# A change to a kernel

A Trainium2 kernel in raw Bass. Each change is traced through the code before it is run; then its result is given, and at the end why.

## The inputs

From the reference program:

~~~python
kernel_name = 'mk_lm_tower_d1_tok_ids1024_r4_a6d61a'
~~~

The reference program's inputs, by name, type and shape:

~~~text
x: int32 [8, 256]
L0_tok_emb: float32 [8000, 256]
L0_tok_pos_emb: float32 [1024, 256]
L0_tok_A_diag: float32 [4, 64]
L0_tok_B: float32 [4, 256, 64]
L0_tok_C: float32 [4, 64, 256]
L0_tok_D: float32 [4, 256, 256]
L0_tok_w1: float32 [4, 256, 1024]
L0_tok_b1: float32 [4, 1024]
L0_tok_w2: float32 [4, 1024, 256]
L0_tok_b2: float32 [4, 256]
L0_tok_ln1_s: float32 [4, 256]
L0_tok_ln1_b: float32 [4, 256]
L0_tok_ln2_s: float32 [4, 256]
L0_tok_ln2_b: float32 [4, 256]
L0_tok_lnf_s: float32 [256]
L0_tok_lnf_b: float32 [256]
L0_attn_Wq: float32 [256, 256]
L0_attn_Wk: float32 [256, 256]
L0_attn_Wv: float32 [256, 256]
L0_attn_Wo: float32 [256, 256]
L0_attn_gamma: float32 [16]
L0_ffn_wqkv: float32 [2, 256, 1536]
L0_ffn_q_scale: float32 [2, 64]
L0_ffn_k_scale: float32 [2, 64]
L0_ffn_wo: float32 [2, 512, 256]
L0_ffn_ln_g: float32 [2, 256]
L0_ffn_ln_b: float32 [2, 256]
L0_ffn_w1: float32 [2, 256, 1364]
L0_ffn_b1: float32 [2, 1364]
L0_ffn_w2: float32 [2, 682, 256]
L0_ffn_b2: float32 [2, 256]
~~~

## The kernel

This version passes the check below. Parts that the changes do not touch are left out, as marked.

~~~python
import concourse.bass as bass
from concourse import mybir
from contextlib import ExitStack
import numpy as np
F32 = mybir.dt.float32
F32R = mybir.dt.float32r
I32 = mybir.dt.int32
U32 = mybir.dt.uint32
ALU = mybir.AluOpType
ACT = mybir.ActivationFunctionType
AX = mybir.AxisListType
ds = bass.ds
P = 128
# ... lines 14 to 16 left out
NG = NT // GT
D = 256
DC = D // P
EPS = 1e-5
def reach(eng, sem, value, sem2=None, value2=None):
    if not isinstance(value, int):
        value = eng.to_reg(value)
    if sem2 is not None and not isinstance(value2, int):
# ... lines 25 to 32 left out
def tower_phase(nc, sems, X, dram, raw, wa):
    L, S, F = 4, 64, 1024
    FC = F // P
    V = dram["L0_tok_emb"].shape[0]
    STEPS = NG
# ... lines 38 to 40 left out
    with ExitStack() as ctx:
        def sb(name, shape, dt=F32):
            return ctx.enter_context(nc.sbuf_tensor("t_" + name, shape, dt))
        def sem(name):
            sems.append(nc.alloc_semaphore("t_" + name))
            return sems[-1]
# ... lines 47 to 92 left out
        def bank(name, n=1):
            return ctx.enter_context(nc.psum_tensor("t_" + name, [P, n, 512], F32))
# ... lines 95 to 117 left out
        pf_free = sem("pf_free")
        u_full, scanned, hs_hi_done, hs_twin, hs_split = sem("u_full"), sem("scanned"), sem("hs_hi_done"), sem("hs_twin"), sem("hs_split")
# ... lines 120 to 126 stand in the diff
            return range(GT * g, GT * g + GT)
        def front_parts(eng, l):
            eng.tensor_copy(b_cat[:, :, 0:S], raw_b[:, :, :])
            eng.tensor_copy(c_hi[:, :], raw_c[:, :])
            eng.tensor_tensor(c_top[:, :], raw_c[:, :], top[:, :], ALU.mult)
            eng.tensor_copy(d_hi[:, :, :], raw_d[:, :, :]).then_inc(front_hi, 1)
            eng.wait_ge(front_hi, l + 1)
            eng.tensor_tensor(b_cat[:, :, S:2 * S], raw_b[:, :, :], b_cat[:, :, 0:S].bitcast(F32), ALU.subtract)
            eng.tensor_tensor(c_cat[:, :], raw_c[:, :], c_top[:, :].bitcast(F32), ALU.subtract)
            eng.tensor_tensor(d_lo[:, :, :], raw_d[:, :, :], d_hi[:, :, :].bitcast(F32), ALU.subtract).then_inc(front_split, 1)
        def num(l, g):
            return l * STEPS + g
        def after(l, g, k):
            return (l + (g + k) // STEPS, (g + k) % STEPS)
        def sync(sp, early):
            sp.dma_start(ids[:, :], dram["x"].rearrange("s (t p) -> p (s t)", p=P)).then_inc(s_ids, 16)
            for l in range(L):
# ... lines 144 to 159 left out
                if l == 0:
                    sp.dma_start(b2_all[:, :], dram["L0_tok_b2"].rearrange("(a l) d -> a (l d)", a=1).broadcast_to([P, L * D])).then_inc(s_b2, 16)
                    sp.wait_ge(s_gather[NG - 1], 16 * GT)
                    for i, name in enumerate(("L0_attn_Wq", "L0_attn_Wk")):
                        sp.dma_start(raw_w[:, :, D * i:D * i + D], dram[name].rearrange("(c p) n -> p c n", p=P)).then_inc(wa_raw, 16)
                    wv = dram["L0_attn_Wv"].rearrange("(c p) (o y j d) -> c o y p j d", p=P, y=2, j=4, d=16)
                    for c in range(DC):
                        raw_v = raw_w[:, c, 2 * D:3 * D].rearrange("p (o j y d) -> p o y j d", j=4, y=2, d=16)
                        for o in range(2):
                            for y in range(2):
                                sp.dma_start(raw_v[:, o, y, :, :], wv[c, o, y]).then_inc(wa_raw, 16)
                    wo = dram["L0_attn_Wo"].rearrange("(o y j d) n -> y j d o n", y=2, j=4, d=16)
                    for y in range(2):
                        for j in range(4):
                            sp.dma_start(raw_o[32 * j + 16 * y:32 * j + 16 * y + 16, :, :], wo[y, j]).then_inc(wa_raw, 16)
            early()
        def tensor(pe, early):
# ... lines 177 to 257 left out
            def step(l, g, front, early=None):
                nx = after(l, g, 1)
                hidden(l, g, 0)
                hidden(l, g, 1)
                if front:
                    transposes(0, *nx)
                for j in range(2, FC):
                    hidden(l, g, j)
                    if front and j == 3:
                        state_in(*nx)
                    if front and j == 4:
                        state_out(*nx)
                    if front and j == FC - 1:
                        transposes(1, *nx)
                    if early:
                        early(j)
                    output(l, g, j - 2)
                output(l, g, FC - 2)
                output(l, g, FC - 1)
                if early:
                    pe.wait_ge(pf_free, num(l, g) * FC + FC + 2)
                    early(FC)
# ... lines 280 to 306 left out
        def scalar(act, early):
# ... lines 308 to 316 left out
            def state_hi(l, g):
                act.wait_ge(scanned, num(l, g) + 2)
                act.activation(hs_hi[:, :], hs[:, :], ACT.Copy).then_inc(hs_hi_done, 1)
                act.activation(hs_cat[0:S, :], hs[0:S, :], ACT.Copy).then_inc(hs_twin, 1)
            def gelu(l, g, j):
# ... lines 322 to 327 left out
                act.activation(g_hi[:, j % 4, :], gf[:, j % 2, :], ACT.Copy).then_inc(g_hi_done, 1)
            def take_ln(l, count):
                act.activation(ln_cur[:, :, :], ln_all[:, :, ds(l * DC, DC)], ACT.Copy).then_inc(cur_ready, 1)
                act.wait_ge(cur_ready, count)
            def take_fb(l, count):
                act.activation(fb_cur[:, :], fb_all[:, ds(l * FC, FC)], ACT.Copy).then_inc(cur_ready, 1)
                act.wait_ge(cur_ready, count)
            def w1_hi_part(l, j, used):
# ... lines 336 to 338 left out
                act.activation(w1_hi[:, :, j * P:(j + 1) * P], raw_1[:, :, j * P:(j + 1) * P], ACT.Copy).then_inc(w1_h, 1)
            def w2_hi_part(l, j, used):
# ... lines 341 to 343 left out
                act.activation(w2_hi[:, j, :], raw_2[:, j, :], ACT.Copy).then_inc(w2_h, 1)
            def step(l, g, front, early=None):
                nx = after(l, g, 1)
                n = num(l, g) * FC
                prep = front and g == STEPS - 1
                if g == 0:
                    act.wait_ge(pf_free, n + 2)
                    take_fb(l, l * 2 + 2)
                if prep:
                    act.wait_ge(nf_done[1], num(l, g) * DC + DC + 1)
                    take_ln(l + 1, l * 2 + 3)
                for j in range(FC):
                    gelu(l, g, j)
                    if front and j == 1:
# ... lines 358 to 364 stand in the diff
                        if j >= 3:
                            w2_hi_part(l + 1, j - 3, n + 4 + j - 2)
                if front:
                    spread(1, *nx)
# ... lines 369 to 376 stand in the diff
                s, b = (ln_cur[:, 2 * k + i, 0:1] for i in range(2))
                act.activation(nf[k][:, 0, :], ps_t[:, 0, :], ACT.Identity, bias=b, scale=s)
                act.activation(nh[k][:, 0, :], ps_t[:, 0, :], ACT.Identity, bias=b, scale=s).then_inc(nf_done[k], 1)
            for k, name in enumerate(("L0_tok_ln1_s", "L0_tok_ln1_b", "L0_tok_ln2_s", "L0_tok_ln2_b")):
                act.dma_start(vec[k * L * DC:(k + 1) * L * DC, :], dram[name].rearrange("l (c p) -> (l c) p", p=P)).then_inc(s_vec, 16)
# ... lines 382 to 388 left out
            act.activation(ln_cur[:, :, :], ps_o[:, 0, 0:NLN].rearrange("p (k m) -> p k m", k=4)[:, :, 0:DC], ACT.Copy).then_inc(cur_ready, 1)
            act.activation(ln_all[:, :, :], ps_o[:, 0, 0:NLN].rearrange("p (k m) -> p k m", k=4), ACT.Copy).then_inc(vec_read, 1)
            act.activation(fb_all[:, :], ps_o[:, 0, NLN:NLN + NFB], ACT.Copy).then_inc(vec_read, 1)
# ... lines 392 to 398 left out
            spread_half(1)
            act.wait_ge(vec_read, 2)
# ... lines 401 to 408 stand in the diff
                return X[:, GT * g:GT * g + GT, :]
            def stats(k, l, g):
# ... lines 411 to 424 left out
            def norm(k, l, g):
# ... lines 426 to 428 left out
                for t in range(GT):
                    ins = dve.tensor_scalar(xn[k][:, t, :], X[:, GT * g + t, :], mv[k][:, t, 0:1], rs[k][:, t:t + 1],
                                            ALU.subtract, ALU.mult)
                ins.then_inc(xn_ready[k], 1)
            def spread_lo(k, l, g):
                n = num(l, g)
                for c in range(DC):
                    dve.wait_ge(nf_done[k], n * DC + c + 2)
                    dve.tensor_tensor(nl[k][:, c, :], nf[k][:, c, :], nh[k][:, c, :].bitcast(F32),
                                      ALU.subtract).then_inc(n_split[k], 1)
            def scan(l, g):
                n = num(l, g)
                dve.wait_ge(u_full, n + 1)
                dve.tensor_tensor_scan(hs[:, :], decay[:, :], ps_u[:, 0, :], 0.0, ALU.mult, ALU.add).then_inc(scanned, 1)
            def state_lo(l, g):
                n = num(l, g)
                dve.wait_ge(hs_hi_done, n + 1)
                dve.tensor_tensor(hs_cat[S:2 * S, :], hs[0:S, :], hs_hi[0:S, :].bitcast(F32), ALU.subtract).then_inc(hs_split, 1)
# ... lines 447 to 453 left out
            def gelu_lo(l, g, j):
                n = num(l, g) * FC + j
                dve.wait_ge(g_hi_done, n + 1)
                dve.tensor_tensor(g_lo[:, j % 4, :], gf[:, j % 2, :], g_hi[:, j % 4, :].bitcast(F32),
                                  ALU.subtract).then_inc(g_split, 1)
# ... lines 459 to 466 left out
            def set_decay(l, count):
                dve.tensor_scalar(decay[:, :], keep[:, :], a_all[:, ds(l, 1)], None, ALU.mult).then_inc(s_decay, 1)
                dve.wait_ge(s_decay, count)
            def step(l, g, front, ahead):
# ... lines 471 to 518 left out
            dve.tensor_scalar(idm[:, :], ids[:, :], 0.0, float(V), ALU.is_lt, ALU.mult).then_inc(s_idm, 1)
# ... lines 520 to 555 left out
            def spread_first(k):
# ... lines 557 to 560 left out
                dve.tensor_scalar(nh[k][:, 1, :], ps_t[:, 1, :], s, b, ALU.mult, ALU.add).then_inc(nf_done[k], 1)
                dve.wait_ge(nf_done[k], DC + 1)
                for c in range(DC):
                    dve.tensor_tensor(nl[k][:, c, :], nf[k][:, c, :], nh[k][:, c, :].bitcast(F32), ALU.subtract).then_inc(n_split[k], 1)
# ... lines 565 to 591 left out
            for g in range(STEPS):
                step(L - 1, g, g < STEPS - 1, g < STEPS - 2)
        def gpsimd(pool, early):
# ... lines 595 to 602 left out
            def split_front(l):
                pool.wait_ge(raw_front, l * 64 + 64)
                reach(pool, y_full, l * STEPS)
                front_parts(pool, l)
            def w1_lo_part(l, j):
                pool.wait_ge(w1_h, l * FC + j + 1)
                col = slice(j * P, (j + 1) * P)
                pool.tensor_tensor(w1_lo[:, :, col], raw_1[:, :, col], w1_hi[:, :, col].bitcast(F32), ALU.subtract).then_inc(w1_split, 1)
            def w2_lo_part(l, j):
                pool.wait_ge(w2_h, l * FC + j + 1)
                pool.tensor_tensor(w2_lo[:, j, :], raw_2[:, j, :], w2_hi[:, j, :].bitcast(F32), ALU.subtract).then_inc(w2_split, 1)
            def step(l, g, front, ahead):
                nx, n2 = after(l, g, 1), after(l, g, 2)
                prep = front and g == STEPS - 1
                if prep:
                    for j in range(4):
                        w1_lo_part(l + 1, j)
                if front and g == STEPS - 2 and ahead:
                    split_front(l + 1)
                if not ahead:
                    early(g, 0)
                if front:
                    rstd(1, *nx)
                    add_bias(*nx)
                if ahead:
                    rstd(0, *n2)
                else:
                    early(g, 1)
                if prep:
                    for j in range(4, FC):
# ... lines 633 to 642 stand in the diff
            pool.wait_ge(s_ident, 1)
            pool.affine_select(out=ident[:, :], in_=ident[:, :], compare_op=ALU.not_equal, fill=1.0, base=0,
# ... lines 645 to 665 left out
            with pool.Fori(0, L - 1) as l:
                for g in range(STEPS):
                    step(l, g, True, True)
            for g in range(STEPS):
                step(L - 1, g, g < STEPS - 1, g < STEPS - 2)
        return (sync, tensor, scalar, vector, gpsimd), dict(front=front_split, w1=w1_split, w2=w2_split, wa=wa_l, layers=L, chunks=FC)
def attention_phase(nc, sems, X, dram, wa, out, raw, qkv, tower):
    H, HD = 16, 16
    ROW = 64
# ... lines 675 to 678 left out
    ST = 2
    STOK = ST * P
    SCORES = 3 * P
    BANKS = 4
    SLOTS = 8
# ... lines 684 to 686 left out
    PARTS = 8
    with ExitStack() as ctx:
        def sb(name, shape, dt=F32):
            return ctx.enter_context(nc.sbuf_tensor("a_" + name, shape, dt))
        def sem(name):
            sems.append(nc.alloc_semaphore("a_" + name))
            return sems[-1]
# ... lines 694 to 697 left out
        gsc = sb("gsc", [P, H])
# ... lines 699 to 703 left out
        rs = [sb(f"rs{k}", [P, ST]) for k in range(2)]
        xn = [sb(f"xn{k}", [P, ST, D]) for k in range(2)]
# ... lines 706 to 713 stand in the diff
        dist = sb("dist", [P, BANKS, SCORES])
        e = sb("e", [P, SLOTS, SCORES])
# ... lines 716 to 718 left out
        ps = ctx.enter_context(nc.psum_tensor("a_ps", [P, 8, 512], F32))
        s_vec, s_ident, s_gsc, s_half, s_pad = (sem(x) for x in ("vec", "ident", "gsc", "half", "pad"))
        s_stored = [sem(f"stored{g}") for g in range(NG - 1)]
        s_qkv, qkv_h, qkv_l = sem("qkv"), sem("qkv_h"), sem("qkv_l")
# ... lines 723 to 729 stand in the diff
        ot_h, ot_split, y_full, y_added = sem("ot_h"), sem("ot_split"), sem("y_full"), sem("y_added")
        PART = 3072 // PARTS
        def qkv_part(w, k):
# ... lines 733 to 738 stand in the diff
            return 0 <= s < M
        def opening_loads(sp):
            sp.wait_ge(tower["front"], tower["layers"])
            sp.dma_start(fs[:, :], dram["L0_tok_lnf_s"].rearrange("(a d) -> a d", a=1).broadcast_to([P, D])).then_inc(s_vec, 16)
            sp.dma_start(fb[:, :], dram["L0_tok_lnf_b"].rearrange("(a d) -> a d", a=1).broadcast_to([P, D])).then_inc(s_vec, 16)
            sp.dma_start(gam[:, :], dram["L0_attn_gamma"].rearrange("(a d) -> a d", a=1).broadcast_to([P, H])).then_inc(s_vec, 16)
# ... lines 745 to 751 left out
        def tensor(pe):
            def turn_x(s, b):
                pe.wait_ge(xn_ready[1], s + 1)
                for c in range(DC):
                    for t in range(ST):
                        mm = pe.transpose(ps[:, b, c * STOK + t * P:c * STOK + (t + 1) * P], xn[1][:, t, c * P:(c + 1) * P], ident[:, :])
                mm.then_inc(t_full, 1)
            def project(t, dst, lo, hi, full):
                tok = slice(t * P, (t + 1) * P)
                for c in range(DC):
                    pe.matmul(dst, nh[:, c, tok], w_hi[:, c, lo:hi], start=(c == 0), stop=False)
                    pe.matmul(dst, nh[:, c, tok], w_lo[:, c, lo:hi], start=False, stop=False)
                    mm = pe.matmul(dst, nl[:, c, tok], w_hi[:, c, lo:hi], start=False, stop=(c == DC - 1))
                mm.then_inc(full, 1)
            def project_qk(s, t, b):
                project(t, ps[:, 2 * b, :], 0, 2 * D, qk_full)
            def project_v(s, t, b):
                project(t, ps[:, 2 * b, 0:D], 2 * D, 3 * D, v_full)
            def first_values():
                for t in range(ST):
                    tok = slice(t * P, (t + 1) * P)
                    dst = ps[:, 1, t * D:(t + 1) * D]
# ... lines 774 to 776 left out
                        pe.matmul(dst, nh[:, c, tok], w_lo[:, c, cols], start=False, stop=False, skip_group_check=True)
                        mm = pe.matmul(dst, nl[:, c, tok], w_hi[:, c, cols], start=False, stop=(t == ST - 1 and c == DC - 1), skip_group_check=True)
# ... lines 779 to 785 stand in the diff
                mm.then_inc(ks_full if i else qs_full, 1)
            def distances(s, c, b):
# ... lines 788 to 793 left out
                for x in range(2):
                    rows = slice(ROW * x, ROW * x + ROW)
                    pe.matmul(ps[:, 2 * b + x, 0:2 * P], kt[rows, c, t1:t1 + P], qt[rows, c, t0:t0 + 2 * P], start=True, stop=True)
                for x in range(2):
                    rows = slice(ROW * x, ROW * x + ROW)
                    mm = pe.matmul(ps[:, 2 * b + x, 2 * P:3 * P], kt[rows, c, t0:t0 + P], qt[rows, c, t0:t0 + P], start=True, stop=True)
                mm.then_inc(d_full, 1)
            def values(s, q, b):
                if q == 0:
                    pe.wait_ge(v_done, 2 * s + 2)
# ... lines 804 to 806 left out
                for late in range(2):
                    for j in range(QUAD):
                        h = QUAD * q + j
                        slot = h % SLOTS
                        dst = ps[32 * j:32 * j + 32, 2 * b + o, 0:STOK]
# ... lines 812 to 817 left out
            def project_out(s, b):
                pe.wait_ge(ot_split, 2 * s + 2)
                for t in range(ST):
                    dst = ps[:, 2 * b, t * D:(t + 1) * D]
# ... lines 822 to 827 left out
            def half(h, turn_first=None):
                a, b, c, d = h, h - 1, h - 2, h - 3
                if real(b):
                    if real(c):
                        pe.wait_ge(relu_done, 8 * c + 2)
# ... lines 833 to 840 left out
                if real(a):
                    if real(b):
                        pe.wait_ge(v_done, 2 * b + 1)
                    turn_x(a, 6)
                if real(c):
                    if real(b):
                        pe.wait_ge(qk_read, 2 * b + 1)
                    else:
                        pe.wait_ge(relu_done, 8 * d + 8)
                    distances(c, 2, 0)
                if real(b):
                    pe.wait_ge(v_done, 2 * b + 2)
                    turn(b, 0, 0, 2)
                if real(c):
                    if real(b):
                        pe.wait_ge(qk_read, 2 * b + 2)
# ... lines 857 to 859 left out
                if real(b):
                    if real(c):
                        pe.wait_ge(relu_done, 8 * c + 3)
                    else:
                        pe.wait_ge(qk_read, 2 * b + 1)
# ... lines 865 to 867 left out
                if real(c):
                    if real(a):
                        pe.wait_ge(n_split, a + 1)
                    elif real(b):
                        pe.wait_ge(v_done, 2 * b + 1)
                    else:
                        pe.wait_ge(relu_done, 8 * c + 2)
                    distances(c, 4, 3)
                if real(b):
                    if real(c):
                        pe.wait_ge(relu_done, 8 * c + 4)
                    else:
                        pe.wait_ge(qk_read, 2 * b + 2)
                    turn(b, 1, 1, 1)
                if real(c):
                    if real(b):
                        pe.wait_ge(kt_done[0], b + 1)
                    else:
                        pe.wait_ge(relu_done, 8 * c + 3)
# ... lines 887 to 892 left out
                    pe.wait_ge(relu_done, 8 * c + 5)
                    distances(c, 6, 3)
                    values(c, 1, 2)
                    pe.wait_ge(relu_done, 8 * c + 6)
                    distances(c, 7, 0)
                if real(d):
                    if real(b):
                        pe.wait_ge(kt_done[1], b + 1)
                    elif real(c):
                        pe.wait_ge(relu_done, 8 * c + 4)
# ... lines 903 to 905 left out
                if real(b):
                    if real(c):
                        pe.wait_ge(relu_done, 8 * c + 7)
# ... lines 909 to 915 left out
                if real(a):
                    if real(c):
                        pe.wait_ge(relu_done, 8 * c + 8)
# ... lines 919 to 922 left out
                if real(b):
                    pe.wait_ge(relu_done, 8 * b + 1)
# ... lines 925 to 950 left out
            def first():
                pe.wait_ge(s_pad, 2)
                pe.wait_ge(v_done, 2)
                pe.wait_ge(qk_read, 1)
# ... lines 955 to 957 left out
                pe.wait_ge(qk_read, 2)
# ... lines 959 to 963 left out
                pe.wait_ge(relu_done, 1)
# ... lines 965 to 968 left out
        def scalar(act):
            def spread(s, b):
                act.wait_ge(t_full, s + 1)
                if s:
                    act.wait_ge(v_full, 2 * s)
                act.activation(nh[:, :, :].rearrange("p c t -> p (c t)"), ps[:, b, :], ACT.Copy).then_inc(nh_done, 1)
            def square(s, t, b):
                act.wait_ge(qk_full, 2 * s + t + 1)
# ... lines 977 to 996 stand in the diff
                    act.wait_ge(pv_done, NQUAD * (s - 1))
                act.activation(value_halves(s % 2 * ST + t), ps[:, 2 * b, 0:D].rearrange("p (g y d) -> p g y d", y=2, d=HD), ACT.Copy).then_inc(v_done, 1)
            def turned_q(s, t, b):
# ... lines 1000 to 1003 left out
                act.activation(qt[:, :, tok], ps[:, 2 * b:2 * b + 2, :].rearrange("p b (h t) -> p (b h) t", t=P), ACT.Copy).then_inc(qt_done, 1)
            def turned_k(s, t, b):
# ... lines 1006 to 1008 left out
                tok = slice((2 * (s % 2) + t) * P, (2 * (s % 2) + t + 1) * P)
                act.activation(kt[:, :, tok], ps[:, 2 * b:2 * b + 2, :].rearrange("p b (h t) -> p (b h) t", t=P), ACT.Copy).then_inc(kt_done[t], 1)
# ... lines 1011 to 1024 stand in the diff
                    act.wait_ge(y_full, s)
                act.activation(ot_hi[:, k, :], ps[:, 2 * b + k, 0:STOK], ACT.Copy).then_inc(ot_h, 1)
            def qkv_first(k):
                act.wait_ge(s_qkv, 16)
# ... lines 1029 to 1043 stand in the diff
                if real(e):
                    spread(e, 6)
# ... lines 1046 to 1052 left out
                    turned_k(f, 1, 1)
                if real(g):
# ... lines 1055 to 1063 stand in the diff
                        spread_first()
                    output_hi(g, 0, 2)
                if real(f):
# ... lines 1067 to 1089 stand in the diff
                    first_kept(1)
            def first():
                turned_q(0, 0, 2)
                turned_q(0, 1, 2)
# ... lines 1094 to 1100 stand in the diff
                if k:
                    dve.wait_ge(h_ready, s + 1)
# ... lines 1103 to 1113 left out
            def norm_apply(s, k):
# ... lines 1115 to 1117 left out
                for t in range(ST):
                    ins = dve.tensor_scalar(xn[k][:, t, :], X[:, ST * s + t, :], mv[k][:, t, 0:1], rs[k][:, t:t + 1], ALU.subtract, ALU.mult)
                ins.then_inc(xn_ready[k], 1)
            def split_x(s, b):
                dve.wait_ge(nh_done, s + 1)
                dve.tensor_tensor(nl[:, :, :].rearrange("p c t -> p (c t)"), ps[:, b, :], nh[:, :, :].rearrange("p c t -> p (c t)").bitcast(F32),
                                  ALU.subtract).then_inc(n_split, 1)
            def norms(s, t):
                dve.wait_ge(sq_done, 2 * s + t + 1)
                if s:
                    dve.wait_ge(stacked, 2 * s + t - 1)
# ... lines 1129 to 1152 stand in the diff
                    dve.wait_ge(d_full, NPAIR * (s - 1))
                tok = slice((2 * (s % 2) + t) * P, (2 * (s % 2) + t + 1) * P)
                dve.tensor_copy(kt[:, :, tok], ps[:, 2 * b:2 * b + 2, :].rearrange("p b (h t) -> p (b h) t", t=P)).then_inc(kt_done[t], 1)
            def clip(s, c, b):
                n = NPAIR * s + c
                dve.wait_ge(d_full, n + 1)
# ... lines 1159 to 1165 stand in the diff
            def add_output(s, b):
                dve.wait_ge(y_full, s + 1)
                x2 = X[:, ST * s:ST * s + ST, :].rearrange("p t d -> p (t d)")
                dve.tensor_tensor(x2, ps[:, 2 * b, :], x2, ALU.add).then_inc(y_added, 1)
            def pads_v():
# ... lines 1171 to 1184 stand in the diff
                    norm_apply(b, 0)
                if real(f):
# ... lines 1187 to 1223 left out
            def opening(g, k):
                if g == NG - 2:
                    if k == 0:
                        dve.wait_ge(tower["front"], tower["layers"])
# ... lines 1228 to 1267 left out
        def gpsimd(pool):
# ... lines 1269 to 1271 left out
            def scale_h(s):
# ... lines 1273 to 1275 left out
                pool.tensor_tensor(X[:, ST * s:ST * s + ST, :], xn[0][:, :, :], fs[:, :].unsqueeze(1).broadcast_to([P, ST, D]), ALU.mult).then_inc(h_mul, 1)
            def bias_h(s):
                pool.wait_ge(h_mul, s + 1)
                xs = X[:, ST * s:ST * s + ST, :]
                pool.tensor_tensor(xs, xs, fb[:, :].unsqueeze(1).broadcast_to([P, ST, D]), ALU.add).then_inc(h_ready, 1)
            def mask(s, c):
                pool.wait_ge(exp_done, NPAIR * s + c + 1)
                first = 2 * c % SLOTS
# ... lines 1284 to 1289 stand in the diff
            def half(h, root_first=None):
                a, b, c, d, e, f = h, h - 1, h - 2, h - 3, h - 4, h - 5
# ... lines 1292 to 1302 stand in the diff
                    root_first()
                if real(b):
# ... lines 1305 to 1309 left out
                    rstd(c, 1)
                if real(f):
                    mask(f, 7)
                if real(e):
# ... lines 1314 to 1319 stand in the diff
                if g == NG - 2:
                    if k == 0:
                        pool.wait_ge(tower["front"], tower["layers"])
# ... lines 1323 to 1327 left out
                        rstd(0, 0)
                        scale_h(0)
# ... lines 1330 to 1335 stand in the diff
                    scale_h(1)
                    bias_h(1)
                    rstd(1, 1)
                    rstd(2, 0)
# ... lines 1340 to 1345 stand in the diff
        return (opening_loads, sync, tensor, scalar, vector, gpsimd), done
WINDOW, HEADS3, HD3 = 128, 8, 64
def constants():
# ... lines 1349 to 1355 left out
    scale = np.power(base[None, :].astype(np.float64), power[:, None])
    scale = np.concatenate([scale, scale], axis=-1)
    cos, sin = np.cos(freqs.astype(np.float64)), np.sin(freqs.astype(np.float64))
    sin = sin * np.where(np.arange(HD3) < HD3 // 2, -1.0, 1.0)[None, :]
    return {"rotary": np.stack([-8 * cos * scale, -8 * sin * scale, cos / scale, sin / scale]).astype(f)}
def window_opening(nc, ctx):
    L, H, HD, INNER, HID = 2, HEADS3, HD3, HEADS3 * HD3, 682
    FC = -(-HID // P)
    IC = INNER // P
    ST = 2
    STOK = ST * P
    SC = 3 * P
    def sb(name, shape, dt=F32):
        return ctx.enter_context(nc.sbuf_tensor("w_" + name, shape, dt, side="right"))
    raw_o = sb("raw_o", [P, IC, D])
    raw_2 = sb("raw_2", [P, FC, D])
    ln_all = sb("ln_all", [P, 2, L * DC])
    b1_all = sb("b1_all", [P, L, 2, FC])
    b2_all = sb("b2_all", [P, L * D])
    tab = sb("tab", [P, L, 4, 2, HD])
# ... lines 1376 to 1393 left out
def window_phase(nc, sems, X, dram, out, raw, qkv, opening, done):
    L, H, HD, INNER, HID = 2, HEADS3, HD3, HEADS3 * HD3, 682
# ... lines 1396 to 1400 left out
    ST = 2
# ... lines 1402 to 1405 left out
    SLOTS = 6
# ... lines 1407 to 1410 left out
    with ExitStack() as ctx:
        def sb(name, shape, dt=F32):
            return ctx.enter_context(nc.sbuf_tensor("w_" + name, shape, dt))
        def sem(name):
            sems.append(nc.alloc_semaphore("w_" + name))
            return sems[-1]
        def bank(name, n=1):
            return ctx.enter_context(nc.psum_tensor("w_" + name, [P, n, 512], F32))
# ... lines 1419 to 1461 left out
        RB = (3, 1, 0, 2)
# ... lines 1463 to 1475 left out
        def real(m):
            return 0 <= m < M
# ... lines 1478 to 1483 left out
        def two(u):
# ... lines 1485 to 1488 left out
        def sync(sp):
# ... lines 1490 to 1527 left out
            def prefetch():
                sp.dma_start(tab[:, 0, :, :, :].rearrange("p k t d -> p (k t) d"),
                             dram["rotary"].rearrange("k (t p) d -> p (k t) d", p=P)).then_inc(S["vec"], 16)
                for k, name in enumerate(("L0_ffn_q_scale", "L0_ffn_k_scale")):
                    src = dram[name].rearrange("(a l) (u d) -> a l u d", a=1, u=2)
                    sp.dma_start(scl[:, k, 0, :], dram[name].rearrange("(a l) d -> a (l d)", a=1).broadcast_to([P, L * HD])).then_inc(S["vec"], 16)
                    for i in range(L):
                        for u in range(2):
                            sp.dma_start(scl[:, k, 1, i * HD + u * (HD // 2):i * HD + (u + 1) * (HD // 2)],
                                         src[:, i, 1 - u, :].broadcast_to([P, HD // 2])).then_inc(S["vec"], 16)
                for k, name in enumerate(("L0_ffn_ln_g", "L0_ffn_ln_b")):
                    sp.dma_start(ln_all[:, k, :], dram[name].rearrange("l (c p) -> p (l c)", p=P)).then_inc(S["vec"], 16)
                sp.dma_start(b2_all[:, :], dram["L0_ffn_b2"].rearrange("(a l) d -> a (l d)", a=1).broadcast_to([P, L * D])).then_inc(S["vec"], 16)
# ... lines 1541 to 1593 left out
        def tensor(pe):
# ... lines 1595 to 1617 left out
            def first_values(t):
# ... lines 1619 to 1625 left out
                mm.then_inc(S["v_full"], 1)
# ... lines 1627 to 1651 left out
            def values(u):
                m, c = divmod(u, NU)
                if c == 0:
                    pe.wait_ge(S["v_done"], 2 * m + 2)
# ... lines 1656 to 1817 left out
            def half(h, last_output=None):
                a, b, c, d, e, f, g = h, h - 1, h - 2, h - 3, h - 4, h - 5, h - 6
                if real(g):
                    if real(c):
                        pe.wait_ge(S["v_done"], 2 * c + 1)
# ... lines 1823 to 1832 left out
                if real(c):
# ... lines 1834 to 1836 left out
                    pe.wait_ge(S["v_done"], 2 * c + 1)
# ... lines 1838 to 1845 left out
                if real(b):
                    if real(c):
                        pe.wait_ge(S["v_done"], 2 * c + 2)
# ... lines 1849 to 1876 left out
                if real(c):
                    pe.wait_ge(S["v_done"], 2 * c + 2)
# ... lines 1879 to 1895 left out
                if real(f):
                    if real(b):
                        pe.wait_ge(S["q_read"], 2 * b + 2)
                    elif real(c):
                        pe.wait_ge(S["v_done"], 2 * c + 2)
# ... lines 1901 to 2003 left out
        def scalar(act):
            def hi_o(l):
                act.wait_ge(S["raw_o"], 16 * l + 16)
                act.wait_ge(S["y_full"], NSQ * l)
                act.activation(wo_hi[:, :, :], raw_o[:, :, :], ACT.Copy).then_inc(S["hi_o"], 1)
            def hi_2(l):
# ... lines 2010 to 2014 left out
                act.activation(w2_hi[:, 0:FC - 1, :], raw_2[:, 0:FC - 1, :], ACT.Copy).then_inc(S["hi_2"], 1)
            def hi_1(l, u):
# ... lines 2017 to 2022 left out
                act.activation(w1_hi[:, :, u, cols], raw_1[:, :, u, cols], ACT.Copy).then_inc(S["hi_1"], 1)
            def hi_qkv(i, full):
# ... lines 2025 to 2027 left out
                act.activation(qkv_hi[:, :, cols], raw_qkv[:, :, cols], ACT.Copy).then_inc(S["hi_qkv"], 1)
            def spread(m, b):
                act.wait_ge(S["t1_full"], m + 1)
                if m:
                    act.wait_ge(S["v_full"], 2 * m)
                act.activation(ah[:, 0, :], ring[:, RB[b], 0:STOK], ACT.Copy)
                act.activation(ah[:, 1, 1:STOK], ring[:, RB[b], STOK:2 * STOK - 1], ACT.Copy).then_inc(S["ah_done"], 1)
            def keep_values(n, t, b):
                act.wait_ge(S["v_full"], 2 * n + t + 1)
                if n >= 2:
                    act.wait_ge(S["pv_done"], NU * (n - 1))
                act.activation(v[:, n % 2 * ST + t, :], ring[:, RB[b], :], ACT.Copy).then_inc(S["v_done"], 1)
            def keep_first(t):
                act.wait_ge(S["v_full"], t + 1)
                act.activation(v[:, t, :], ps_d[:, t, :], ACT.Copy).then_inc(S["v_done"], 1)
            def squares(n, t, i, b):
# ... lines 2044 to 2046 left out
                if 2 * n + t == 0:
                    act.wait_ge(done["v_full"], 2 * NSQ)
                act.activation(m2[:, i, :], ring[:, RB[b], :], ACT.Square).then_inc(S[f"sq_{i}"], 1)
            def root(n, t):
# ... lines 2051 to 2053 left out
                act.activation(y0[:, t, :, :], lg[:, t, :, :], ACT.Exp, scale=-0.5).then_inc(S["y0_done"], 1)
            def turned(n, t, i, b):
# ... lines 2056 to 2062 left out
                act.activation(dst[:, :, tok], ring[:, RB[b], :].rearrange("p (c t) -> p c t", t=P), ACT.Copy).then_inc(S["kt_done" if i else "qt_done"], 1)
            def probabilities(k):
# ... lines 2065 to 2067 left out
                act.activation(pr[:, k % SLOTS, P:SC], pr[:, k % SLOTS, P:SC], ACT.Exp, scale=-1.0,
                               bias=mx[:, k % (2 * H), 1:2], accum_out=rsum[:, k % SLOTS, 1:2]).then_inc(S["p_done"], 1)
            def output_hi(u):
# ... lines 2071 to 2074 left out
                act.activation(ot_hi[:, c, half_of(m)], ps_a[:, 0, 0:STOK], ACT.Copy).then_inc(S["ot_h"], 1)
# ... lines 2076 to 2083 left out
            def affine(f, p):
                act.wait_ge(S["t2_full"], f + 1)
                if f == M - 1:
                    act.wait_ge(S["v_full"], 2 * M)
# ... lines 2088 to 2282 left out
        def vector(dve):
# ... lines 2284 to 2310 left out
            def rotate(n, t, i, b):
# ... lines 2312 to 2315 left out
                src = ring[:, RB[b], :].rearrange("p (h d) -> p h d", d=HD)
# ... lines 2317 to 2791 left out
def program(nc, dram, out):
    with ExitStack() as ctx:
# ... lines 2794 to 2827 left out
        with nc.Block() as block:
# ... lines 2829 to 2838 left out
            def _(pe):
                early_half, _, first = a_tensor(pe)
                half, tail, turn_first = w_tensor(pe)
# ... lines 2842 to 2901 left out
def kernel(**inputs):
# ... lines 2903 to 2906 left out
    for name, a in {**{n: inputs[n] for n in _INS}, **constants()}.items():
        a = np.ascontiguousarray(a)
        arrays[f"in_{name}"] = a
        dram[name] = nc.dram_tensor(f"in_{name}", a.shape, mybir.dt.from_np(a.dtype), kind="ExternalInput").ap()
# ... lines 2911 to 2913 left out
~~~

## The check

Each version is built for the chip and then run in the instruction-level simulator with its race detector on. The run must end, and the outputs must be finite and agree with the reference within bounds. A version can fail by a data race, a semaphore race, a deadlock, NaN or inf, wrong values, a read of memory that it has not written, or a refusal by the build. The simulator fills memory that was never written with NaN and refuses most reads of bytes that still belong to an earlier tile. The race detector takes semaphore waits and drains, with what follows from them, as order. Queue order serves between TensorE's matmuls and transposes, except in the row-tile case below; on another engine it does not order a compute instruction's write after an earlier compute instruction's read, whatever the distance. It also counts as data races, when nothing orders them, two engines on one PSUM bank and 32-partition quadrant, reads included; two matmuls from different row tiles of one tiling mode into one bank and quadrant; and two Pool instructions in which different Q7 cores both read or both write the same 16 partitions, the cores being counted from each operand's start partition. A wait on an engine's compute instruction covers its earlier compute instructions. Most reads of SBUF or PSUM bytes last written under another tensor's name are refused, padding included.

## Change 1, to the kernel above

~~~diff
--- before.py
+++ after.py
@@ -120,7 +120,7 @@
         y_full, f_full = sem("y_full"), sem("f_full")
         g_hi_done, g_split, g_used = sem("g_hi_done"), sem("g_split"), sem("g_used")
         raw_w, raw_o = attention_raw(raw)
-        wa_raw, wa_h, wa_l = sem("wa_raw"), sem("wa_h"), sem("wa_l")
+        wa_raw, wa_k, wa_h, wa_l = sem("wa_raw"), sem("wa_k"), sem("wa_h"), sem("wa_l")
         wa_parts = [(wa[0][:, c, :], wa[1][:, c, :], raw_w[:, c, :]) for c in range(DC)]
         wa_parts += [(wa[2][:, c, :], wa[3][:, c, :], raw_o[:, c, :]) for c in range(DC)]
         def tiles(g):
@@ -358,7 +358,7 @@
                         spread(0, *nx)
                     if front and j == 3:
                         state_hi(*nx)
-                    if early:
+                    if early and not front:
                         early(j)
                     if prep:
                         w1_hi_part(l + 1, j, n + j + 1)
@@ -369,8 +369,14 @@
                 if prep:
                     for j in range(FC - 3, FC):
                         w2_hi_part(l + 1, j, n + 4 + j + 1)
-                if isinstance(l, int):
+                if isinstance(l, int) and g == STEPS - 2:
+                    early(-1)
+                if isinstance(l, int) and g < DC:
                     act.wait_ge(wa_raw, 16 * 18)
+                    keys = raw_w[:, g, D:2 * D]
+                    act.activation(keys, keys, ACT.Copy, scale=-2.0).then_inc(wa_k, 1)
+                    act.activation(wa_parts[DC + g][0], wa_parts[DC + g][2], ACT.Copy).then_inc(wa_h, 1)
+                    act.wait_ge(wa_k, g + 1)
                     act.activation(wa_parts[g][0], wa_parts[g][2], ACT.Copy).then_inc(wa_h, 1)
             def spread_half(k):
                 act.wait_ge(t_full[k], 2)
@@ -401,8 +407,9 @@
             with act.Fori(0, L - 1) as l:
                 for g in range(STEPS):
                     step(l, g, True)
-            for g in range(STEPS - 1):
+            for g in range(STEPS - 2):
                 step(L - 1, g, True)
+            step(L - 1, STEPS - 2, True, early)
             step(L - 1, STEPS - 1, False, early)
         def vector(dve, early):
             def grp(g):
@@ -633,10 +640,10 @@
                         w1_lo_part(l + 1, j)
                     for j in range(FC):
                         w2_lo_part(l + 1, j)
-                if isinstance(l, int):
-                    pool.wait_ge(wa_h, g + 1)
-                    hi, lo, whole = wa_parts[g]
-                    pool.tensor_tensor(lo, whole, hi.bitcast(F32), ALU.subtract).then_inc(wa_l, 1)
+                if isinstance(l, int) and g < DC:
+                    for i, (hi, lo, whole) in enumerate((wa_parts[DC + g], wa_parts[g])):
+                        pool.wait_ge(wa_h, 2 * g + i + 1)
+                        pool.tensor_tensor(lo, whole, hi.bitcast(F32), ALU.subtract).then_inc(wa_l, 1)
                 if not ahead:
                     early(g, 2)
             pool.memset(ident[:, :], 0.0).then_inc(s_ident, 1)
@@ -706,8 +713,8 @@
         nh = sb("nh", [P, DC, STOK], F32R)
         nl = sb("nl", [P, DC, STOK], F32R)
         nrm = [sb(f"nrm{t}", [P, 2 * H]) for t in range(ST)]
-        qs = [sb(f"qs{t}", [P, H, ROW], F32R) for t in range(ST)]
-        ks = [sb(f"ks{t}", [P, H, ROW], F32R) for t in range(ST)]
+        KEYS = (H + 1) * ROW
+        qk = [sb(f"qk{t}", [P, 2 * KEYS + ROW], F32R) for t in range(ST)]
         v = sb("v", [P, 2 * ST, H, 2 * HD])
         qt = sb("qt", [P, HP, 2 * STOK], F32R)
         kt = sb("kt", [P, HP, 2 * STOK], F32R)
@@ -723,7 +730,7 @@
         st_done, mv_done, ve_done, rs_done, xn_ready = ([sem(f"{x}{k}") for k in range(2)] for x in ("st", "mv", "ve", "rs", "xn"))
         h_mul, h_ready = sem("h_mul"), sem("h_ready")
         t_full, nh_done, n_split = sem("t_full"), sem("nh_done"), sem("n_split")
-        qk_full, v_full, sq_done, q_hi, k_hi, qk_read, v_done = (sem(x) for x in ("qk_full", "v_full", "sq_done", "q_hi", "k_hi", "qk_read", "v_done"))
+        qk_full, v_full, sq_done, qk_hi, twin, qk_read, v_done = (sem(x) for x in ("qk_full", "v_full", "sq_done", "qk_hi", "twin", "qk_read", "v_done"))
         nrm_done, nrm_hi, stacked, qs_full, ks_full, qt_done = (sem(x) for x in ("nrm", "nrm_hi", "stacked", "qs_full", "ks_full", "qt_done"))
         kt_done = [sem(f"kt_done{t}") for t in range(ST)]
         d_full, relu_done, exp_done, masked, pv_done = (sem(x) for x in ("d_full", "relu", "exp", "masked", "pv"))
@@ -733,6 +740,12 @@
             return w[:, :, :].rearrange("p c n -> p (c n)")[:, k * PART:(k + 1) * PART]
         def qkv_raw(k):
             return raw[:, k * PART:(k + 1) * PART]
+        def stacked_rows(t, i):
+            return qk[t][:, i * KEYS:i * KEYS + H * ROW].rearrange("p (h r) -> p h r", r=ROW)
+        def pair(t, q_at, k_at, n):
+            apart = KEYS + k_at - q_at
+            both = qk[t][:, q_at:q_at + 2 * apart].rearrange("p (i w) -> p i w", i=2)
+            return both[:, :, 0:H * ROW].rearrange("p i (h r) -> p i h r", r=ROW)[:, :, :, 0:n]
         def value_halves(tile):
             return v[:, tile, :, :].rearrange("p (g y) (u d) -> p g (y u) d", y=2, d=HD)[:, :, 0:4:3, :]
         def real(s):
@@ -779,7 +792,8 @@
                 mm.then_inc(v_full, 2)
             def turn(s, t, i, b):
                 pe.wait_ge(stacked, 2 * s + t + 1)
-                src = ks[t] if i else qs[t]
+                pe.wait_ge(twin, 2 * s + t + 1)
+                src = stacked_rows(t, i)
                 for hp in range(HP):
                     mm = pe.transpose(ps[:, 2 * b + hp // 4, (hp % 4) * P:(hp % 4 + 1) * P],
                                       src[:, 2 * hp:2 * hp + 2, :].rearrange("p h r -> p (h r)").bitcast(F32), ident[:, :])
@@ -977,20 +991,12 @@
                 if s:
                     act.wait_ge(nrm_done, 2 * s + t - 1)
                 act.activation(sq[t][:, :], ps[:, 2 * b, :], ACT.Square).then_inc(sq_done, 1)
-            def query_hi(s, t, b):
+            def stack_hi(s, t, b):
                 act.wait_ge(qk_full, 2 * s + t + 1)
                 if s:
                     act.wait_ge(qs_full, 2 * s + t - 1)
-                q = ps[:, 2 * b, 0:D].rearrange("p (h d) -> p h d", h=H)
-                act.activation(qs[t][:, :, 0:HD], q, ACT.Copy)
-                act.activation(qs[t][:, :, HD:2 * HD], q, ACT.Copy).then_inc(q_hi, 1)
-            def key_hi(s, t, b):
-                act.wait_ge(qk_full, 2 * s + t + 1)
-                if s:
                     act.wait_ge(ks_full, 2 * s + t - 1)
-                k = ps[:, 2 * b, D:2 * D].rearrange("p (h d) -> p h d", h=H)
-                act.activation(ks[t][:, :, 0:HD], k, ACT.Copy, scale=-2.0)
-                act.activation(ks[t][:, :, 2 * HD:3 * HD], k, ACT.Copy, scale=-2.0).then_inc(k_hi, 1)
+                act.activation(pair(t, 0, 0, HD), ps[:, 2 * b, :].rearrange("p (i h d) -> p i h d", i=2, d=HD), ACT.Copy).then_inc(qk_hi, 1)
             def keep_values(s, t, b):
                 act.wait_ge(v_full, 2 * s + t + 1)
                 if s >= 2:
@@ -1011,14 +1017,10 @@
             def kernel_exp(s, c):
                 n = NPAIR * s + c
                 act.wait_ge(relu_done, n + 1)
-                if n == 0:
-                    act.wait_ge(s_gsc, 1)
                 if n >= SLOTS // 2:
                     act.wait_ge(pv_done, n // 2 - 1)
-                for x in range(2):
-                    h = 2 * c + x
-                    ins = act.activation(e[:, h % SLOTS, :], dist[:, h % BANKS, :], ACT.Exp, scale=gsc[:, h:h + 1])
-                ins.then_inc(exp_done, 1)
+                h = 2 * c
+                act.activation(e[:, h % SLOTS:h % SLOTS + 2, :], dist[:, h % BANKS:h % BANKS + 2, :], ACT.Exp).then_inc(exp_done, 1)
             def output_hi(s, k, b):
                 act.wait_ge(pv_done, NQUAD * s + 2 * k + 2)
                 if s:
@@ -1029,15 +1031,12 @@
                 act.activation(qkv_part(qkv[0], k), qkv_raw(k), ACT.Copy).then_inc(qkv_h, 1)
             def half(h, spread_first=None):
                 a, b, c, d, e, f, g, h = h, h - 1, h - 2, h - 3, h - 4, h - 5, h - 6, h - 7
-                parts = range(2 * g, 2 * g + 2)
                 if real(h):
                     output_hi(h, 1, 2)
                 if real(f):
-                    query_hi(f, 0, 0)
-                    key_hi(f, 1, 1)
+                    stack_hi(f, 1, 1)
                     square(f, 1, 1)
                     keep_values(f, 0, 3)
-                    query_hi(f, 1, 1)
                     keep_values(f, 1, 2)
                 if real(g):
                     kernel_exp(g, 1)
@@ -1055,9 +1054,6 @@
                     kernel_exp(g, 4)
                     kernel_exp(g, 5)
                     kernel_exp(g, 6)
-                if g < PARTS // 2:
-                    for k in parts:
-                        qkv_first(k)
                 if real(g):
                     kernel_exp(g, 7)
                     if spread_first:
@@ -1067,23 +1063,30 @@
                     kernel_exp(f, 0)
                 if real(e):
                     square(e, 0, 0)
-                    key_hi(e, 0, 0)
+                    stack_hi(e, 0, 0)
             def first_kept(t):
                 act.wait_ge(v_full, 2)
                 act.activation(value_halves(t), ps[:, 1, t * D:(t + 1) * D].rearrange("p (g y d) -> p g y d", y=2, d=HD), ACT.Copy).then_inc(v_done, 1)
             def opening(j):
                 if j == 2:
                     spread(0, 3)
+                if j == -1:
+                    for k in range(PARTS // 2):
+                        qkv_first(k)
+                if j == 1:
+                    qkv_first(PARTS // 2)
+                if j == 3:
+                    qkv_first(PARTS // 2 + 1)
                 if j == 4:
                     act.wait_ge(s_pad, 1)
                     square(0, 0, 0)
-                    key_hi(0, 0, 0)
+                    stack_hi(0, 0, 0)
                 if j == 5:
-                    query_hi(0, 0, 0)
                     square(0, 1, 1)
+                    qkv_first(PARTS // 2 + 2)
                 if j == 6:
-                    key_hi(0, 1, 1)
-                    query_hi(0, 1, 1)
+                    stack_hi(0, 1, 1)
+                    qkv_first(PARTS // 2 + 3)
                 if j == 7:
                     spread(1, 3)
                     first_kept(0)
@@ -1094,7 +1097,7 @@
                 turned_k(0, 1, 1)
                 kernel_exp(0, 0)
                 square(1, 0, 0)
-                key_hi(1, 0, 0)
+                stack_hi(1, 0, 0)
             return half, opening, first
         def vector(dve):
             def norm_stats(s, k):
@@ -1129,24 +1132,18 @@
                 dve.tensor_reduce(nrm[t][:, :], sq[t][:, :].rearrange("p (h d) -> p h d", d=HD), AX.X, ALU.add).then_inc(nrm_done, 1)
             def stack(s, t, b):
                 n = 2 * s + t
-                q = ps[:, 2 * b, 0:D].rearrange("p (h d) -> p h d", h=H)
-                k = ps[:, 2 * b, D:2 * D].rearrange("p (h d) -> p h d", h=H)
-                dve.wait_ge(nrm_done, n + 1)
+                dve.wait_ge(qk_hi, n + 1)
                 if s:
                     dve.wait_ge(qs_full, n - 1)
-                dve.tensor_copy(qs[t][:, :, 3 * HD:3 * HD + 1], nrm[t][:, 0:H].unsqueeze(2))
-                if s:
                     dve.wait_ge(ks_full, n - 1)
-                dve.tensor_copy(ks[t][:, :, 3 * HD + 2:3 * HD + 3], nrm[t][:, H:2 * H].unsqueeze(2)).then_inc(nrm_hi, 1)
-                dve.wait_ge(q_hi, n + 1)
-                dve.tensor_tensor(qs[t][:, :, 2 * HD:3 * HD], q, qs[t][:, :, 0:HD].bitcast(F32), ALU.subtract)
-                dve.wait_ge(k_hi, n + 1)
-                dve.scalar_tensor_tensor(ks[t][:, :, HD:2 * HD], k, -2.0, ks[t][:, :, 0:HD].bitcast(F32), ALU.mult, ALU.subtract).then_inc(qk_read, 1)
+                dve.tensor_tensor(pair(t, 2 * HD, HD, HD), ps[:, 2 * b, :].rearrange("p (i h d) -> p i h d", i=2, d=HD),
+                                  pair(t, 0, 0, HD).bitcast(F32), ALU.subtract).then_inc(qk_read, 1)
+                both = nrm[t][:, :].rearrange("p (i h d) -> p i h d", i=2, d=1)
+                hi, lo = pair(t, 3 * HD, 3 * HD + 2, 1), pair(t, 3 * HD + 1, 3 * HD + 3, 1)
+                dve.wait_ge(nrm_done, n + 1)
+                dve.tensor_copy(hi, both).then_inc(nrm_hi, 1)
                 dve.wait_ge(nrm_hi, n + 1)
-                dve.tensor_tensor(qs[t][:, :, 3 * HD + 1:3 * HD + 2], nrm[t][:, 0:H].unsqueeze(2),
-                                  qs[t][:, :, 3 * HD:3 * HD + 1].bitcast(F32), ALU.subtract)
-                dve.tensor_tensor(ks[t][:, :, 3 * HD + 3:3 * HD + 4], nrm[t][:, H:2 * H].unsqueeze(2),
-                                  ks[t][:, :, 3 * HD + 2:3 * HD + 3].bitcast(F32), ALU.subtract).then_inc(stacked, 1)
+                dve.tensor_tensor(lo, both, hi.bitcast(F32), ALU.subtract).then_inc(stacked, 1)
             def turned_k(s, t, b):
                 dve.wait_ge(ks_full, 2 * s + t + 1)
                 if s >= 2:
@@ -1159,7 +1156,8 @@
                 if n >= 2:
                     dve.wait_ge(exp_done, n - 1)
                 two = slice(2 * (c % 2), 2 * (c % 2) + 2)
-                dve.tensor_scalar(dist[:, two, :], ps[:, 2 * b:2 * b + 2, 0:SCORES], 0.0, None, ALU.max).then_inc(relu_done, 1)
+                rate = gsc[:, 2 * c:2 * c + 2].unsqueeze(2).broadcast_to([P, 2, SCORES])
+                dve.scalar_tensor_tensor(dist[:, two, :], ps[:, 2 * b:2 * b + 2, 0:SCORES], 0.0, rate, ALU.max, ALU.mult).then_inc(relu_done, 1)
             def output_lo(s, k, b):
                 dve.wait_ge(ot_h, 2 * s + k + 1)
                 dve.tensor_tensor(ot_lo[:, k, :], ps[:, 2 * b + k, 0:STOK], ot_hi[:, k, :].bitcast(F32), ALU.subtract).then_inc(ot_split, 1)
@@ -1171,14 +1169,14 @@
                 dve.memset(v[:, :, :, :].rearrange("p t (g y) r -> p t g (y r)", y=2)[:, :, :, HD:3 * HD], 0.0).then_inc(s_pad, 1)
             def pads():
                 for t in range(ST):
-                    dve.memset(qs[t][:, :, 3 * HD + 2:3 * HD + 4].bitcast(F32), 1.0)
-                    dve.memset(qs[t][:, :, 3 * HD + 4:ROW].bitcast(F32), 0.0)
-                    dve.memset(ks[t][:, :, 3 * HD:3 * HD + 2].bitcast(F32), 1.0)
-                    ins = dve.memset(ks[t][:, :, 3 * HD + 4:ROW].bitcast(F32), 0.0)
+                    dve.memset(stacked_rows(t, 0)[:, :, 3 * HD + 2:3 * HD + 4].bitcast(F32), 0.25)
+                    dve.memset(stacked_rows(t, 1)[:, :, 3 * HD:3 * HD + 2].bitcast(F32), 1.0)
+                    ins = dve.memset(pair(t, 3 * HD + 4, 3 * HD + 4, ROW - 3 * HD - 4).bitcast(F32), 0.0)
                 ins.then_inc(s_pad, 1)
             def scale_gamma():
                 dve.wait_ge(s_vec, 16 * VECS)
                 dve.tensor_scalar(gsc[:, :], gam[:, :], -SCALE, None, ALU.mult).then_inc(s_gsc, 1)
+                dve.wait_ge(s_gsc, 1)
             def half(h, norm_first=None):
                 a, b, c, d, e, f, g = h, h - 1, h - 2, h - 3, h - 4, h - 5, h - 6
                 if real(b):
@@ -1284,6 +1282,9 @@
                 diag = e[:, first:first + 2, P:3 * P].rearrange("p x (b k) -> p x b k", k=P)
                 pool.affine_select(out=diag, in_=diag, compare_op=ALU.is_gt, fill=zero, base=0,
                                    pattern=[[0, 2], [0, 2], [-1, P]], channel_multiplier=1).then_inc(masked, 1)
+            def stack_twin(s, t):
+                pool.wait_ge(qk_hi, 2 * s + t + 1)
+                pool.tensor_copy(pair(t, HD, 2 * HD, HD), pair(t, 0, 0, HD).bitcast(F32)).then_inc(twin, 1)
             def qkv_rest(k):
                 pool.wait_ge(qkv_h, k + 1)
                 pool.tensor_tensor(qkv_part(qkv[1], k), qkv_raw(k), qkv_part(qkv[0], k).bitcast(F32), ALU.subtract).then_inc(qkv_l, 1)
@@ -1292,11 +1293,11 @@
                 g = h - 6
                 if real(c):
                     bias_h(c)
-                if 0 <= g < PARTS // 2:
-                    qkv_rest(2 * g)
-                    qkv_rest(2 * g + 1)
                 if real(f):
                     mask(f, 2)
+                if real(e):
+                    stack_twin(e, 1)
+                if real(f):
                     mask(f, 3)
                     mask(f, 4)
                 if root_first:
@@ -1314,6 +1315,8 @@
                     mask(e, 0)
                 if real(a):
                     rstd(a, 0)
+                if real(d):
+                    stack_twin(d, 0)
                 if real(e):
                     mask(e, 1)
             def opening(g, k):
@@ -1330,6 +1333,9 @@
                         bias_h(0)
                     if k == 1:
                         rstd(0, 1)
+                    if k == 2:
+                        for i in range(PARTS // 2):
+                            qkv_rest(i)
                     return
                 if k == 0:
                     rstd(1, 0)
@@ -1340,6 +1346,12 @@
                     scale_h(2)
                 if k == 2:
                     rstd(3, 0)
+                    stack_twin(0, 0)
+                    for i in range(3):
+                        qkv_rest(PARTS // 2 + i)
+                    stack_twin(0, 1)
+                    qkv_rest(PARTS - 1)
+                    stack_twin(1, 0)
             zero = pool.to_reg(0.0)
             return half, opening
         done = dict(stored=s_stored, qkv_l=qkv_l, v_full=v_full, relu=relu_done, y_full=y_full, y_added=y_added)
~~~

### Trace

**Step 1. The hunks in order.**
- Tower semaphores: `wa_k` is added.
- ACT `step`: `early(j)` runs only when `not front`. After the spread, `early(-1)` runs at g == STEPS-2. For g < DC, the Wk columns of `raw_w` are scaled by -2 in place, then part DC+g and part g are rounded.
- ACT main loop: step STEPS-2 receives `early`.
- Pool `step`: two low parts per g < DC, waiting `wa_h` at 2g+i+1.
- `qs`/`ks` become one `qk[t]` of 2240 columns. `q_hi`/`k_hi` become `qk_hi` and `twin`. Views `stacked_rows` and `pair` are added.
- PE `turn`: also waits `twin` at 2s+t+1.
- ACT `stack_hi` replaces `query_hi`/`key_hi`. `kernel_exp` is one instruction without a scale. The `qkv_first` calls move to the opening.
- DVE `stack` is rewritten, `clip` multiplies by `gsc`, the pads become 0.25/1.0/0.0, and `scale_gamma` waits `s_gsc`.
- Pool: `stack_twin` is added in `half` and in `opening`; `qkv_rest` moves to the opening.

**Step 2. Tower weights.** The old code indexed four `wa_parts` by g over STEPS, so STEPS = 4 and DC = 2. `wa_raw` receives 2 + 8 + 8 = 18 DMAs, which matches 16*18. ACT's `wa_h` order is part 2, part 0, part 3, part 1. Pool waits 1, 2, 3, 4 for the same order, and `wa_l` still ends at 4. Part g reads the scaled keys after `act.wait_ge(wa_k, g + 1)`. Pool's read of `whole` follows a later ACT increment, so the scaling is covered.

**Step 3. Do the values still agree?** Keys are projected as -2k, so their squared norm is 4|k|². The query row's 0.25 columns multiply the key norm and give |k|². Columns read q: hi, hi, lo and k: hi, lo, hi, which gives three products. `clip` computes max(d, 0) times -SCALE·gamma, and the exponential then needs no scale. The values agree.

**Step 4. Is `pair` in bounds?** KEYS is 17*64 = 1088. The second half starts at q_at + apart = KEYS + k_at, as intended. The smallest apart is 1088 - 16 = 1072, above 1024. The end is 2176 + 2·k_at - q_at, at most 2229 (q_at 49, k_at 51), below 2240. All accesses fit. The tiles grow by 1536 bytes in all; the total cannot be formed from the printed lines.

**Step 5. Operand legality.** The low-part subtract takes PSUM as one input and SBUF as the other. `clip` takes PSUM with a broadcast SBUF `gsc`. Pool's `stack_twin` touches SBUF only. The views have at most three free dims.

**Step 6. PSUM sharing after dropping the early `nrm_done` wait.** Can DVE's subtract read the bank while ACT's `square` reads it? In `half`, `stack_hi(f, 1, 1)` now precedes `square(f, 1, 1)`, so `qk_hi` alone would not cover the square. However, `nrm_done` is raised by DVE's own `norms`, and the old `stack` began with that wait. `norms(s,t)` must therefore stand earlier on DVE, and it waits `sq_done`. DVE has thus waited for the square, and `qk_read` still covers both ACT reads.

**Step 7. Reuse of `qk[t]`.** ACT waits `qs_full` and `ks_full` at 2s+t-1, the turns of s-1. Those turns waited `stacked` and `twin`. The scheme holds only if `twin` counts exactly one copy per (s, t), in that order.

**Step 8. Exponentials.** The old s_gsc wait on ACT is gone with its reader, and DVE now waits s_gsc itself. dist slots h%4 and h%4+1 match `two`, and e slots likewise. `relu_done`, `exp_done` and `pv_done` keep their counts.

**Step 9. Which Pool halves run?** The printed Pool `opening` holds, at g == NG-1, `rstd(1, 0)`, `scale_h(1)`, `bias_h(1)`, `rstd(1, 1)`, `rstd(2, 0)`, `scale_h(2)`, and `rstd(3, 0)`. With the calls at g == NG-2, that is the work of halves 0 to 3. It has no `bias_h(2)` and no mask. The only other `bias_h` call is `if real(c): bias_h(c)` in `half`, with c = h-2, so `half(4)` must run. `mask(0, 0)` and `mask(0, 1)` also come only from `real(e)` with e = h-4 = 0. The call itself is in left-out lines, but the passing version needs it.

**Step 10. What does `half(4)` do now?** With h = 4, d = 1 and e = 0, and both are real. The new lines `if real(e): stack_twin(e, 1)` and `if real(d): stack_twin(d, 0)` issue `stack_twin(0, 1)` and `stack_twin(1, 0)`. The new `opening` at k == 2 already issues `stack_twin(0, 0)`, `stack_twin(0, 1)` and `stack_twin(1, 0)`. Pool's sequence is therefore:
- opening: (0,0), (0,1), (1,0), giving twin 1, 2, 3;
- half(4): (0,1), (1,0) again, giving twin 4, 5;
- half(5): (1,1), (2,0), giving twin 6, 7.

**Step 11. Does any line make the repeat harmless?** The repeated `stack_twin(0, 1)` waits only `qk_hi` ≥ 2, already met. It reads the hi columns of `qk[1]` and writes their twin columns. ACT's next write there is `stack_hi(1, 1, 1)`, which waits `qk_full` 4, `qs_full` 2 and `ks_full` 2. None of these is raised by Pool, and `twin` 2, which the turns of (0,1) needed, came from the opening's copy. The repeated read and ACT's write are therefore unordered in the printed waits.

The count fails too. `turn(1, 1, ...)` waits `twin` ≥ 4, which the repeat of (0,1) satisfies. The true copy of (1,1) brings the count only to 6, so PE may transpose `qk[1]` while Pool still has to write it. From there every twin wait is two copies early.

**Step 12. Other risk.** Pool now reaches `bias_h(2)` only after `stack_twin(1, 0)` has waited for `qk_hi` 3. If DVE waits `h_ready` 3 before the `clip(0, 0)` that ACT's `first()` needs, this would be a cycle. DVE's order there is left out, so it is not decided.

**Step 13. Weighing.** The arithmetic, the bounds and the PSUM handover close. The doubled `stack_twin` calls follow from printed lines plus the necessity of `half(4)`. They leave Pool against ACT, and Pool against PE, unordered on `qk[1]`, which a race detector should report whatever the timing. Wrong values could follow only behind that. A deadlock on unseen DVE order is a lesser possibility. The forecast is a data race.

Verdict before the run: it fails with a data race (chance of passing: 14 in 100).

### Result

The version deadlocked.

~~~text
DeadlockException: Deadlock detected!
simulate(): machine quiescent with 6 timeline(s) still parked — deadlock:
  Core 0: PL waits for ACT, ACT waits for PL.
  The program has branches, so an instruction said to be still to come may never run.
  Core 0: PL is stuck at I-4202 (TensorCopy, kernel.py:1287): a_qk_hi (Sem195) is 2 and must be >= 3. ACT I-10811 (Activation, kernel.py:999) would add 1, but comes 12 instructions after I-4209, where ACT is stuck; 13 more instructions would add to it.
  Core 0: ACT is stuck at I-4209 (EventSemaphore, just after kernel.py:1069): barrier_Pool_Activation_PE_DVE_SP_release (Sem97) is 0 and must be >= 1. PL I-4218 (EventSemaphore, just before kernel.py:2836) would add 4, but comes 4 instructions after I-4202, where PL is stuck; 3 more instructions would add to it.
  Core 0: PE is stuck at I-4211 (EventSemaphore, just after kernel.py:798): barrier_Pool_Activation_PE_DVE_SP_release (Sem97) is 0 and must be >= 1. PL I-4218 (EventSemaphore, just before kernel.py:2836) would add 4, but comes 4 instructions after I-4202, where PL is stuck; 3 more instructions would add to it.
  Core 0: SP is stuck at I-4215 (EventSemaphore, just after kernel.py:759): barrier_Pool_Activation_PE_DVE_SP_release (Sem97) is 0 and must be >= 1. PL I-4218 (EventSemaphore, just before kernel.py:2836) would add 4, but comes 4 instructions after I-4202, where PL is stuck; 3 more instructions would add to it.
  ... the rest is left out
~~~

## Trying a fix

PL's line stands at `stack_twin(1, 0)`: `a_qk_hi` is 2 and must be 3. `stack_hi(0, 0, 0)` and `stack_hi(0, 1, 1)` gave the 2. The third is `stack_hi(1, 0, 0)`, likely the one in ACT's `first()`. ACT's own line has it parked after `first_kept(1)`, at a barrier needing 1 from Pool, 4 instructions behind PL's wait. The opening call that the change added closes this cycle. The copy must come after the barrier, where `stack_twin(d, 0)` of the likely `half(4)`, step 10, already supplies it. Deleting the opening call is therefore enough. The same slip remains for `(0, 1)`: opening and `half(4)` both issue it. The opening copy stays, so `half` must skip e = 0.

~~~diff
--- before.py
+++ after.py
@@ -1296,5 +1296,5 @@
                 if real(f):
                     mask(f, 2)
-                if real(e):
+                if 0 < e < M:
                     stack_twin(e, 1)
                 if real(f):
@@ -1352,5 +1352,4 @@
                     stack_twin(0, 1)
                     qkv_rest(PARTS - 1)
-                    stack_twin(1, 0)
             zero = pool.to_reg(0.0)
             return half, opening
~~~

Pool's opening now needs only `qk_hi` 2, which ACT reaches before the barrier. The copies run (0,0), (0,1), (1,0), (1,1), once each, so `twin` again matches 2s+t+1 in `turn`. The third copy comes after `mask(0, 0)`, and ACT's `first()` issues `stack_hi(1, 0, 0)` after `kernel_exp(0, 0)`, so that order closes. Left-out DVE and PE orders may hide another deadlock or race behind the first one, and the space total is unseen. A pass is more likely than not. Chance of passing: 75 in 100.

The patched version passed the check.

The run confirms that the cycle is gone and that the patched version, with both edits in it, meets no other failure in the simulator; it was not run on a chip. The patch cures the fault and gives up only the early issue of the (1, 0) copy. The bound `0 < e < M` was not tested alone, so the repeat of (0, 1) is not proven to fail. That `half(4)` and `first()` run after the barrier was a guess at left-out lines.

## Why change 1 failed

The rule that decides the case comes from the message: the barrier releases no engine until Pool arrives, so whatever Pool waits for before it must be raised before it. The code's counts put only two `qk_hi` increments in ACT's `opening`.

Before the change Pool's `opening` had no wait on any increment from the query and key rounding; the low parts and the stacking were left to DVE and ACT.

A chip would hang too: the Trainium skill's hang page lists unsatisfiable semaphore waits as a cause of kernel hangs.

The trace in hindsight. Step 12 went wrong. It named the very wait, "`stack_twin(1, 0)` has waited for `qk_hi` 3", but tested only a cycle through `h_ready` and DVE. It did not ask whether ACT's `first()` can proceed beside Pool's `opening`.

Printed code gave a hint that it cannot. ACT returns `half, opening, first` separately, only `first` and `half` hold a `stack_hi` for s = 1, and on PE `early_half, _, first = a_tensor(pe)` discards the second result. This suggests that `opening` runs elsewhere, earlier. The barrier itself is not printed. Step 13 then ranked a deadlock as "a lesser possibility", although this wait precedes the repeats it chose.

Steps 10 and 11 pointed to a second fault, the repeated copies. The count of 4, 5, 6, 7 follows from the printed lines once `half(4)` runs, but the run stopped before it, so the predicted race was not run. In the patched version each pair is copied once, so `turn(1, 1, ...)` again needs the copy of (1, 1).

To carry over. When a wait is added to a prologue that is separated from the next stage by an all-engine barrier, count the increments that other engines issue before that barrier. When the prologue takes over a pipelined loop's work, check that the loop's first trips do not repeat it.
